# Group norm, selective scan, directional and deformable convolutions over eight images

A Trainium2 kernel in Tile, and a series of changes to it. Each change is traced through the code, then its result is given.

`layer0` cuts each of 8 images into 4 chunks of 1024 pixels. For every chunk it runs 16 scan steps: TensorE spreads `dt` and `u` into PSUM, ScalarE takes the exponential, VectorE scans, GpSimd weighs `hb` in place, and TensorE sums over the states. The preparation of later chunks and the ends of earlier ones are events keyed by step number; in one step they run in planning order, after that step's decay, carry, scan and weigh calls. Inside `tc.manual_schedule()` the written order is each engine's order, and small PSUM results, that of `norms` among them, share the single slot of tag `g`. The later layers keep the images in the two `X` tiles of the pool `big` for the directional convolutions, the offsets, the sampling and the final normalisation.

## The inputs

The reference program's inputs, by name, type and shape:

~~~text
x: float32 [8, 128, 64, 64]
L0_conv_conv_w: float32 [64, 64, 3, 3]
L0_conv_conv_b: float32 [64]
L0_conv_expand_w: float32 [64, 128]
L0_conv_concat_w: float32 [128, 64]
L0_conv_concat_b: float32 [64]
L0_conv_ln_g: float32 [64]
L0_conv_ln_b: float32 [64]
L0_conv_in_w: float32 [64, 256]
L0_conv_in_b: float32 [256]
L0_conv_conv1d_w: float32 [3, 128]
L0_conv_conv1d_b: float32 [128]
L0_conv_xproj_w: float32 [128, 36]
L0_conv_dt_w: float32 [4, 128]
L0_conv_dt_b: float32 [128]
L0_conv_A_log: float32 [128, 16]
L0_conv_D_ssm: float32 [128]
L0_conv_out_w: float32 [128, 64]
L0_conv_out_b: float32 [64]
L1_conv_w_down: float32 [128, 128, 9]
L1_conv_w_up: float32 [128, 128, 9]
L1_conv_w_right: float32 [128, 128, 9]
L1_conv_w_left: float32 [128, 128, 9]
L2_conv_w1: float32 [128, 128, 5, 1]
L2_conv_w3: float32 [128, 1, 3, 1]
L2_conv_w4: float32 [128, 3, 1, 8]
L3_conv_offset_w: float32 [27, 128, 3, 3]
L3_conv_offset_b: float32 [27]
L3_conv_dcn_w: float32 [128, 128, 3, 3]
L3_conv_dcn_b: float32 [128]
L3_conv_gamma: float32 [128]
L3_conv_beta: float32 [128]
~~~

## The kernel

This version passes the check below. Parts that the changes do not touch are left out, as marked.

~~~python
from contextlib import ExitStack
import numpy as np
import concourse.bass as bass
import concourse.tile as tile
from concourse import mybir
from concourse._compat import with_exitstack
from concourse.masks import make_identity
F32 = mybir.dt.float32
I32 = mybir.dt.int32
AF = mybir.ActivationFunctionType
ALU = mybir.AluOpType
PSUM = bass.MemoryType.PSUM
DRAM = bass.MemoryType.DRAM
P = 128
B, C, H, W = 8, 128, 64, 64
HW = H * W
NB2 = B // 2
GC, D, DI, N, R, KC = 64, 64, 128, 16, 4, 3
T = 512
TR = T // W
NCH = HW // T
KK = 9
SIDE = H + 3
NT = HW // P
@with_exitstack
def conv_preact_kernel(ctx: ExitStack, tc: tile.TileContext, a: dict, out: bass.AP):
    nc = tc.nc
    x_in = a["x"].rearrange("b c h w -> b c (h w)")
    y_out = out.rearrange("b c h w -> b c (h w)")
    const = ctx.enter_context(tc.tile_pool(name="const", bufs=1))
    small = ctx.enter_context(tc.tile_pool(name="small", bufs=2))
    dram = ctx.enter_context(tc.tile_pool(name="dram", bufs=1, space=DRAM))
    ident = const.tile([P, P], F32, name="ident")
    make_identity(nc, ident)
    gmat = const.tile([P, P], F32, name="gmat")
    nc.gpsimd.memset(gmat, 0.25)
    gview = gmat.rearrange("p (g q) -> p g q", q=4)
    nc.gpsimd.affine_select(
        out=gview, in_=gview, pattern=[[-4, 32], [0, 4]], compare_op=ALU.is_ge,
        fill=0.0, base=0, channel_multiplier=1,
    )
    nc.gpsimd.affine_select(
        out=gview, in_=gview, pattern=[[4, 32], [0, 4]], compare_op=ALU.is_ge,
        fill=0.0, base=3, channel_multiplier=-1,
    )
    eps = const.tile([P, 1], F32, name="eps")
    nc.gpsimd.memset(eps, 1e-5)
    x1d = [dram.tile([C, HW], F32, name=f"x1d{b}") for b in range(B)]
    x3d = [dram.tile([C, HW], F32, name=f"x3d{b}") for b in range(B)]
    tables = [dram.tile([SIDE * SIDE, 4 * C], F32, name=f"table{b}") for b in range(B)]
    def group_stats(src, psum, tag):
        st = small.tile([P, 8, 6], F32, name="gn_st")
        for i in range(8):
            nc.vector.bn_stats(st[:, i, :], src[:, i * 512 : (i + 1) * 512])
        mv = small.tile([P, 2], F32, name="gn_mv")
        nc.vector.bn_aggr(mv, st.rearrange("p a s -> p (a s)"))
        ps = psum.tile([P, 512], F32, tag=tag, name="gn_ps")
        nc.tensor.matmul(ps[:, 0:1], lhsT=gmat, rhs=mv[:, 0:1], start=True, stop=True)
        gm = small.tile([P, 1], F32, name="gn_mean")
        nc.vector.tensor_copy(gm, ps[:, 0:1])
        dm = small.tile([P, 1], F32, name="gn_dm")
        nc.vector.tensor_sub(dm, mv[:, 0:1], gm)
        vv = small.tile([P, 1], F32, name="gn_vv")
        nc.vector.scalar_tensor_tensor(vv, dm, dm, mv[:, 1:2], ALU.mult, ALU.add)
        nc.tensor.matmul(ps[:, 1:2], lhsT=gmat, rhs=vv, start=True, stop=True)
        sd = small.tile([P, 1], F32, name="gn_sd")
        nc.scalar.activation(sd, ps[:, 1:2], AF.Sqrt, bias=eps)
        rs = small.tile([P, 1], F32, name="gn_rs")
        nc.vector.reciprocal(rs, sd)
        return gm, rs
    def rows(ap):
        return ap.rearrange("p (r w) -> p r w", w=W)
    norm1 = const.tile([P, B, 2], F32, name="norm1")
    layer0(tc, a, ident, gmat, x_in, x1d, norm1)
    big = ctx.enter_context(tc.tile_pool(name="big", bufs=1))
    X = [big.tile([P, NB2, HW], F32, name=f"X{i}") for i in range(2)]
    def slot(b):
        return X[b // NB2][:, b % NB2, :]
# ... lines 79 to 84 left out
    layer2_and_samples(tc, a, ident, slot, x1d, x3d, tables, group_stats, rows)
    layer3(tc, a, ident, eps, slot, x3d, tables, y_out)
def layer0(tc, a, ident, gmat, x_in, x1d, norm1):
    nc = tc.nc
    CH = 2 * T
    CR = CH // W
    NCK = HW // CH
    with ExitStack() as ctx:
        wp = ctx.enter_context(tc.tile_pool(name="l0w", bufs=1))
        w2 = ctx.enter_context(tc.tile_pool(name="l0", bufs=2))
        pbc = ctx.enter_context(tc.tile_pool(name="l0bc", bufs=2, space=PSUM))
        py = ctx.enter_context(tc.tile_pool(name="l0y", bufs=1, space=PSUM))
        pcv = ctx.enter_context(tc.tile_pool(name="l0cv", bufs=2, space=PSUM))
        pg = ctx.enter_context(tc.tile_pool(name="l0g", bufs=1, space=PSUM))
        def load(name, shape, *parts):
            t = wp.tile(shape, F32, name=name)
            for sl, src in parts:
                nc.sync.dma_start(t[sl], src)
            return t
        ALL, LO, HI = slice(0, P), slice(0, 64), slice(64, P)
        both = lambda src: ((LO, src), (HI, src))
        expand_t = load("expand_t", [P, D], (ALL, a["expand_t"]))
        concat_w = load("concat_w", [P, D], (ALL, a["concat_w"]))
# ... lines 108 to 111 left out
        concat_b = load("concat_b", [P, 1], *both(a["concat_b"]))
        ln_g = load("ln_g", [P, 1], *both(a["ln_g"]))
        ln_b = load("ln_b", [P, 1], *both(a["ln_b"]))
        in_b = load("in_b", [DI, 2], (ALL, a["in_b"]))
        c1_w = load("c1_w", [DI, KC], (ALL, a["conv1d_w"]))
        c1_rows = load("c1_rows", [P, KC * DI], (ALL, a["conv1d_rows"].to_broadcast([P, KC * DI])))
        c1_b = load("c1_b", [DI, 1], (ALL, a["conv1d_b"]))
        dt_b = load("dt_b", [DI, 1], (ALL, a["dt_b"]))
        d_ssm = load("d_ssm", [DI, 1], (ALL, a["D_ssm"]))
        a_neg = load("a_neg", [DI, N], (ALL, a["A_log"]))
        conv = load("conv", [P, 9, GC], (HI, a["conv_w"]))
        out_w = load("out_w", [DI, D], (ALL, a["out_w"]))
        out_b = load("out_b", [P, 1], *both(a["out_b"]))
        bias = [
            load("bias0", [P, 1], (HI, a["conv_b"])),
            load("bias1", [P, 1], (LO, a["conv_b"])),
        ]
        with tc.manual_schedule():
            nc.scalar.preload_act_table_set("exp_and_others")
            nc.vector.tensor_add(bias[0][LO], out_b[LO], concat_b[LO])
            nc.vector.tensor_add(bias[1][HI], out_b[HI], concat_b[HI])
            eps = wp.tile([P, 1], F32, name="eps0")
            nc.gpsimd.memset(eps, 1e-5)
            def ps_g(name):
                return pg.tile([P, T], F32, tag="g", name=name)
            avg = wp.tile([P, P], F32, name="avg")
            nc.gpsimd.memset(avg, 0.0)
            nc.gpsimd.memset(avg[LO, 0:D], 1.0 / D)
            nc.gpsimd.memset(avg[HI, D:P], 1.0 / D)
            ps = ps_g("ps_ec")
            nc.tensor.matmul(ps[LO, 0:D], lhsT=expand_t, rhs=concat_w, start=True, stop=True)
            ec = wp.tile([D, D], F32, name="ec")
            nc.vector.tensor_copy(ec, ps[LO, 0:D])
            row = wp.tile([D, 1], F32, name="row")
            nc.vector.reduce_sum(row, ec, axis=mybir.AxisListType.X)
            nc.vector.tensor_scalar_mul(row, row, -1.0 / D)
            ecc = wp.tile([D, D], F32, name="ecc")
# ... lines 149 to 151 left out
            cbc = wp.tile([P, 1], F32, name="cbc")
# ... lines 153 to 160 left out
            w_k = wp.tile([P, KC, DI], F32, name="w_k")
# ... lines 162 to 164 left out
            b_xc = wp.tile([DI, KC], F32, name="b_xc")
# ... lines 166 to 171 left out
            w_dt = wp.tile([DI, DI], F32, name="w_dt")
            nc.vector.tensor_copy(w_dt, ps[:, 0:DI])
            w_bc = wp.tile([DI, 2, 8, N], F32, name="w_bc")
# ... lines 175 to 180 left out
            quad = wp.tile([P, 32], F32, name="quad")
# ... lines 182 to 184 left out
            m_u = wp.tile([P, 4, 8, N], F32, name="m_u")
# ... lines 186 to 188 left out
            m_dt = wp.tile([P, 4, 8, N], F32, name="m_dt")
# ... lines 190 to 192 left out
            m_y = wp.tile([P, 4, 32], F32, name="m_y")
# ... lines 194 to 202 left out
            def norms(mv, gm, rs, name):
# ... lines 204 to 206 left out
                dm = w2.tile([P, 2], F32, name=f"{name}_dm")
# ... lines 208 to 212 left out
                nc.tensor.matmul(ps[:, 0:1], lhsT=gmat, rhs=dm[:, 1:2], start=True, stop=True)
                nc.scalar.activation(dm[:, 0:1], ps[:, 0:1], AF.Ln, bias=eps)
                nc.scalar.activation(rs, dm[:, 0:1], AF.Exp, scale=-0.5)
            total = B * NCK
            norm0 = {}
            S = {}
            events = {}
            def at(when, what):
                events.setdefault(when, []).append(what)
            def plan_stats(b, t0):
                st = w2.tile([P, 8, 6], F32, name="st0")
                def part(i):
                    xs = w2.tile([P, T], F32, name="x_st")
                    nc.sync.dma_start(xs, x_in[b][:, i * T : (i + 1) * T])
                    at_next = lambda: nc.vector.bn_stats(st[:, i, :], xs)
                    return at_next
                def done():
                    mv = w2.tile([P, 2], F32, name="mv0")
                    nc.vector.bn_aggr(mv, st.rearrange("p a s -> p (a s)"))
                    gm = w2.tile([P, 1], F32, name="gm0")
                    rs = w2.tile([P, 1], F32, name="rs0")
                    norms(mv, gm, rs, "n0")
                    norm0[b] = gm, rs
                for i in range(8):
                    box = {}
                    at(t0 + 2 * i, lambda i=i, box=box: box.update(f=part(i)))
                    at(t0 + 2 * i + 3, lambda box=box: box["f"]())
                at(t0 + 19, done)
            def t_log(s):
                nc.scalar.activation(s["sq"], s["ps_v"], AF.Ln, bias=eps)
            def plan_chunk(c):
                b, g = c // NCK, c % NCK
                r0 = g * CR
                t0 = 16 * c
                s = S[c] = {}
                lo, hi = max(0, r0 - 1), min(H, r0 + CR + 1)
                first = lo - (r0 - 1)
                n_rows = hi - lo
                def load_x():
                    s["xr"] = w2.tile([P, CR + 2, W], F32, name="xr", bufs=4)
                    nc.sync.dma_start(
                        s["xr"][:, first : first + n_rows, :], x_in[b].rearrange("p (r w) -> p r w", w=W)[:, lo:hi, :]
                    )
                def normalize():
                    gm, rs = norm0[b]
                    s["xn"] = w2.tile([P, CR + 2, W], F32, name="xn", bufs=4)
                    sl = slice(first, first + n_rows)
                    nc.vector.tensor_scalar(s["xn"][:, sl, :], s["xr"][:, sl, :], gm, rs, ALU.subtract, ALU.mult)
                def half_x(h, rows=LO):
                    return s["xn"][rows, 1 + 8 * h : 9 + 8 * h, :].rearrange("p r w -> p (r w)")
                def t_product():
                    s["ps_t"] = ps_g("ps_t")
                    for h, sl in enumerate((LO, HI)):
                        nc.tensor.matmul(s["ps_t"][sl, :], lhsT=ecc, rhs=half_x(h), start=True, stop=True)
                def t_square():
                    s["tc"] = w2.tile([P, T], F32, name="tcen")
                    s["sq"] = w2.tile([P, T], F32, name="sq")
                    nc.scalar.activation(s["sq"], s["ps_t"], AF.Square, bias=cbc)
                    nc.scalar.activation(s["tc"], s["ps_t"], AF.Identity, bias=cbc)
                def t_var():
                    s["ps_v"] = ps_g("ps_var")
                    nc.tensor.matmul(s["ps_v"], lhsT=avg, rhs=s["sq"], start=True, stop=True)
                def t_rs():
                    nc.scalar.activation(s["sq"], s["sq"], AF.Exp, scale=-0.5)
                def t_norm():
                    q = s["q"] = w2.tile([P, KC - 1 + T], F32, name="q")
                    if g == 0:
                        nc.gpsimd.memset(q[LO, 0 : KC - 1], 0.0)
                    nc.gpsimd.tensor_mul(q[:, KC - 1 :], s["tc"], s["sq"])
                def t_edge():
                    q = s["q"]
                    if g:
                        nc.scalar.copy(q[LO, 0 : KC - 1], S[c - 1]["q"][HI, T:])
                    nc.scalar.copy(q[HI, 0 : KC - 1], q[LO, T:])
                def xs_product():
                    q = s["q"]
                    s["ps_x"] = [pcv.tile([P, T], F32, tag="cv", name="ps_x") for _ in range(2)]
                    for k in range(KC):
                        for h, sl in enumerate((LO, HI)):
                            nc.tensor.matmul(
                                s["ps_x"][h], lhsT=w_k[sl, k, :], rhs=q[sl, k : k + T],
                                start=(k == 0), stop=(k == KC - 1),
                            )
                def z_product():
                    q = s["q"]
                    s["ps_z"] = [pcv.tile([P, T], F32, tag="cv", name="ps_z") for _ in range(2)]
                    for h, sl in enumerate((LO, HI)):
                        nc.tensor.matmul(
                            s["ps_z"][h], lhsT=in_w[sl, DI:], rhs=q[sl, KC - 1 :], start=True, stop=True
                        )
                def xs_silu():
                    xc = s["xc"] = w2.tile([DI, 2, T], F32, name="xc", bufs=3)
                    for h in range(2):
                        ps = s["ps_x"][h]
                        edge = KC - 1 if g == 0 and h == 0 else 0
                        nc.scalar.activation(xc[:, h, edge:], ps[:, edge:], AF.Silu, bias=b_xc[:, 2:3])
                        for i in range(edge):
                            nc.scalar.activation(
                                xc[:, h, i : i + 1], ps[:, i : i + 1], AF.Silu, bias=b_xc[:, i : i + 1]
                            )
                def z_silu():
                    zs = s["zs"] = w2.tile([DI, 2, T], F32, name="zs", bufs=3)
                    for h in range(2):
                        nc.scalar.activation(zs[:, h], s["ps_z"][h], AF.Silu, bias=in_b[:, 1:2])
                    nc.scalar.preload_act_table_set("exp_and_others")
                def v_product(h):
                    s["ps_dt"] = ps_g("ps_v")
                    nc.tensor.matmul(s["ps_dt"], lhsT=w_dt, rhs=s["xc"][:, h], start=True, stop=True)
                def v_exp(h):
                    e = s["e", h] = w2.tile([DI, T], F32, name="e")
                    rv = s["rv", h] = w2.tile([DI, T], F32, name="rv")
                    nc.scalar.activation(e, s["ps_dt"], AF.Abs, bias=dt_b)
                    nc.scalar.activation(rv, s["ps_dt"], AF.Relu, bias=dt_b)
                    nc.scalar.activation(e, e, AF.Exp, scale=-1.0)
                def logs():
                    for h in range(2):
                        ln = s["ln", h] = w2.tile([DI, T], F32, name="ln")
                        nc.scalar.activation(ln, s["e", h], AF.Ln, bias=1.0)
                    if c + 1 < total:
                        t_log(S[c + 1])
                    nc.scalar.preload_act_table_set("exp_and_others")
                def v_round(h):
                    w = s["w", h] = w2.tile([DI, T], F32, name="w")
                    nc.vector.tensor_scalar(w, s["e", h], 1.0, 1.0, ALU.add, ALU.subtract)
                def v_sum(h):
                    if h == 0:
                        s["dt"] = w2.tile([DI, 2, T], F32, name="dt")
                        s["u"] = w2.tile([DI, 2, T], F32, name="u")
                    e, w = s["e", h], s["w", h]
                    nc.gpsimd.tensor_sub(w, e, w)
                    nc.gpsimd.tensor_add(w, w, s["ln", h])
                    nc.gpsimd.tensor_add(s["dt"][:, h], w, s["rv", h])
                    nc.gpsimd.tensor_mul(s["u"][:, h], s["dt"][:, h], s["xc"][:, h])
                def bc_product(i, h):
                    s["ps_bc"] = ps_g("ps_bc")
                    nc.tensor.matmul(
                        s["ps_bc"], lhsT=w_bc[:, i].rearrange("p d n -> p (d n)"), rhs=s["xc"][:, h],
                        start=True, stop=True,
                    )
                def bc_copy(i, h):
                    if i == 0:
                        s["bc", h] = w2.tile([P, 2, T], F32, name="bc", bufs=3)
                    nc.scalar.copy(s["bc", h][:, i], s["ps_bc"])
                def y_gate(h):
                    y = s["y", h] = w2.tile([DI, T], F32, name="y", bufs=3)
                    nc.vector.scalar_tensor_tensor(y, s["xc"][:, h], d_ssm, s["ps_y", h], ALU.mult, ALU.add)
                def y_mul(h):
                    y = s["y", h]
                    nc.gpsimd.tensor_mul(y, y, s["zs"][:, h])
                taps = [4] + [k for k in range(9) if k != 4]
                def conv_taps(ks):
                    if 4 in ks:
                        s["ps_c"] = [pcv.tile([P, T], F32, tag="cv", name="ps_c") for _ in range(2)]
                        for h, sl in enumerate((LO, HI)):
                            nc.tensor.matmul(s["ps_c"][h][sl], lhsT=ec, rhs=half_x(h), start=True, stop=False)
                    for k in ks:
                        dy, dx = k // 3 - 1, k % 3 - 1
                        for h, sl in enumerate((HI, LO)):
                            q0 = r0 + 8 * h
                            o0, o1 = max(0, -(q0 + dy)), min(TR, H - q0 - dy)
# ... lines 373 to 379 left out
                def y_product():
                    for h, sl in enumerate((LO, HI)):
                        nc.tensor.matmul(s["ps_c"][h][sl], lhsT=out_w, rhs=s["y", h], start=False, stop=True)
                def out_relu():
                    res = s["res"] = w2.tile([P, 2, T], F32, name="res")
                    ps = s["ps_c"]
                    nc.scalar.activation(res[:, 0], ps[0], AF.Relu, bias=bias[0])
                    nc.scalar.activation(res[HI, 1], ps[1][LO], AF.Relu, bias=bias[1][LO])
                    nc.scalar.activation(res[LO, 1], ps[1][HI], AF.Relu, bias=bias[1][HI])
                def out_add():
                    res = s["res"]
                    xr = s["xr"][:, 1 : 1 + CR, :].rearrange("p r w -> p (r w)")
                    res = res.rearrange("p h t -> p (h t)")
                    nc.gpsimd.tensor_add(res, res, xr)
                    nc.sync.dma_start(x1d[b][:, g * CH : (g + 1) * CH], res)
                def out_stats():
                    if g == 0:
                        s["st"] = w2.tile([P, 8, 6], F32, name="st1")
                    else:
                        s["st"] = S[c - 1]["st"]
                    for h in range(2):
                        nc.vector.bn_stats(s["st"][:, 2 * g + h, :], s["res"][:, h])
                    if g == NCK - 1:
                        mv = w2.tile([P, 2], F32, name="mv1")
                        nc.vector.bn_aggr(mv, s["st"].rearrange("p a s -> p (a s)"))
                        norms(mv, norm1[:, b, 0:1], norm1[:, b, 1:2], "n1")
                at(t0 - 33, load_x)
                at(t0 - 29, normalize)
                at(t0 - 26, t_product)
                at(t0 - 25, t_square)
                at(t0 - 24, t_var)
                if c == 0:
                    at(t0 - 23, lambda: t_log(s))
                at(t0 - 23, t_rs)
                at(t0 - 22, t_norm)
                at(t0 - 20, t_edge)
                at(t0 - 15, xs_product)
                at(t0 - 14, xs_silu)
                at(t0 - 14, z_product)
                at(t0 - 14, z_silu)
                for h in range(2):
                    at(t0 - 12 + h, lambda h=h: v_product(h))
                    at(t0 - 11 + h, lambda h=h: v_exp(h))
                    at(t0 - 10 + h, lambda h=h: v_round(h))
                    at(t0 - 6 + 2 * h, lambda h=h: v_sum(h))
                at(t0 - 7, logs)
                for i, h in ((0, 0), (1, 0), (0, 1), (1, 1)):
                    when = t0 - 5 + 2 * h + i
                    at(when, lambda i=i, h=h: bc_product(i, h))
                    at(when + 1, lambda i=i, h=h: bc_copy(i, h))
                for h in range(2):
                    at(t0 + 8 * h + 10, lambda h=h: y_gate(h))
                    at(t0 + 8 * h + 11, lambda h=h: y_mul(h))
                for i, ks in enumerate((taps[0:1], taps[1:3], taps[3:5], taps[5:7], taps[7:9])):
                    at(t0 + 22 + i, lambda ks=ks: conv_taps(ks))
                at(t0 + 26, y_product)
                at(t0 + 27, out_relu)
                at(t0 + 28, out_add)
                at(t0 + 33, out_stats)
            def where(i):
                return i // 16, i // 8 % 2, i // 2 % 4, 2 * (i % 2)
            steps = {}
            def spread(i, mask, src):
                c, h, r, j0 = where(i)
                for j in (0, 1):
                    q = slice(32 * (j0 + j), 32 * (j0 + j) + 32)
                    nc.tensor.matmul(
                        steps[i]["bc"][:, j, :],
                        lhsT=mask[q, r].rearrange("p d n -> p (d n)"),
                        rhs=S[c][src][q, h, :],
                        start=True, stop=True,
                    )
            def step_decay(i):
                steps[i] = {"bc": pbc.tile([P, 2, T], F32, name="bc_ps")}
                spread(i, m_dt, "dt")
                da = steps[i]["da"] = w2.tile([P, 2, T], F32, name="da")
                nc.scalar.activation(da, steps[i]["bc"], AF.Exp)
            def step_scan(i):
                c, h, r, j0 = where(i)
                s, st = S[c], steps[i]
                if r == 0 and j0 == 0:
                    s["carry", h] = w2.tile([P, 4, 4], F32, name="carry")
                nc.vector.tensor_mul(
                    st["bc"], st["bc"], s["bc", h][:, 0].unsqueeze(1).to_broadcast([P, 2, T])
                )
                hb = st["hb"] = w2.tile([P, 2, T], F32, name="hb", bufs=5)
                for j in (0, 1):
                    if h:
                        start = s["carry", 0][:, r, j0 + j : j0 + j + 1]
                    elif c % NCK:
                        start = S[c - 1]["carry", 1][:, r, j0 + j : j0 + j + 1]
                    else:
                        start = 0.0
                    nc.vector.tensor_tensor_scan(
                        hb[:, j, :], st["da"][:, j, :], st["bc"][:, j, :], start, ALU.mult, ALU.add
                    )
            def step_carry(i):
                c, h, r, j0 = where(i)
                nc.scalar.copy(S[c]["carry", h][:, r, j0 : j0 + 2], steps[i]["hb"][:, :, T - 1])
            def step_weigh(i):
                c, h, r, j0 = where(i)
                hb = steps[i]["hb"]
                nc.gpsimd.tensor_mul(hb, hb, S[c]["bc", h][:, 1].unsqueeze(1).to_broadcast([P, 2, T]))
            def round_sum(i):
                c, h, r, _ = where(i)
                if r == 0:
                    S[c]["ps_y", h] = py.tile([DI, T], F32, name="ps_y")
                for j in range(4):
                    nc.tensor.matmul(
                        S[c]["ps_y", h][32 * j : 32 * j + 32, :],
                        lhsT=m_y[:, r, :],
                        rhs=steps[i + j // 2]["hb"][:, j % 2, :],
                        start=(r == 0), stop=(r == 3),
                    )
            n_steps = 16 * total
            for c in range(total):
                plan_chunk(c)
                if c % NCK == 0:
                    plan_stats(c // NCK, 16 * c - 57)
            for i in range(min(events), n_steps + 40):
                if 0 <= i + 1 < n_steps:
                    step_decay(i + 1)
                if 0 <= i - 1 < n_steps:
                    step_carry(i - 1)
                if 0 <= i + 1 < n_steps:
                    spread(i + 1, m_u, "u")
                if 0 <= i < n_steps:
                    step_scan(i)
                if 0 <= i - 1 < n_steps:
                    step_weigh(i - 1)
                for what in events.pop(i, ()):
                    what()
                if i % 2 and 0 <= i - 3 < n_steps:
                    round_sum(i - 3)
def layer1(tc, a, X):
    nc = tc.nc
    K, PAD = 9, 4
    with ExitStack() as ctx:
        wp = ctx.enter_context(tc.tile_pool(name="l1w", bufs=1))
        pp = ctx.enter_context(tc.tile_pool(name="l1ps", bufs=2, space=PSUM))
        for name in ("w_down", "w_up", "w_right", "w_left"):
            w = wp.tile([P, K, P], F32, name=name)
# ... lines 522 to 527 left out
            for s in range(1, H):
                cur = H - 1 - s if reverse else s
                prev = cur + 1 if reverse else cur - 1
                for i, v in enumerate(views):
                    ps = pp.tile([P, NB2, W], F32, tag=f"ps{i}", name=f"ps{i}")
# ... lines 533 to 544 left out
def layer2_and_samples(tc, a, ident, slot, x1d, x3d, tables, group_stats, rows):
    nc = tc.nc
    with ExitStack() as ctx:
        wp = ctx.enter_context(tc.tile_pool(name="l2w", bufs=1))
        w2 = ctx.enter_context(tc.tile_pool(name="l2", bufs=2))
        pp = ctx.enter_context(tc.tile_pool(name="l2ps", bufs=4, space=PSUM))
        po = ctx.enter_context(tc.tile_pool(name="l2om", bufs=1, space=PSUM))
        w1 = wp.tile([P, 5, P], F32, name="w1")
        nc.sync.dma_start(w1, a["w1"])
        w3 = wp.tile([P, 3], F32, name="w3")
        nc.sync.dma_start(w3, a["w3"])
        w4s = wp.tile([P, 3, 8], F32, name="w4s")
        nc.sync.dma_start(w4s, a["w4"])
        w4 = wp.tile([P, 3, P], F32, name="w4")
# ... lines 559 to 563 left out
        offw = wp.tile([P, KK, 3 * KK], F32, name="offw")
        nc.sync.dma_start(offw, a["offset_w"])
        offb = wp.tile([3 * KK, 1], F32, name="offb")
        nc.sync.dma_start(offb, a["offset_b"])
        base_i = wp.tile([P, NT, 3, 3, 2], I32, name="base_i")
# ... lines 569 to 578 left out
        base = wp.tile([P, NT, 2 * KK], F32, name="base")
        nc.vector.tensor_copy(base, base_i.rearrange("p t i j c -> p t (i j c)"))
        zero = wp.tile([SIDE, 2, C], F32, name="zero")
# ... lines 582 to 596 left out
        t1 = wp.tile([P, H + 2, W], F32, name="t1")
        nc.gpsimd.memset(t1, 0.0)
        for b in range(B):
            xb = slot(b)
            x3b = rows(xb)
            for q in range(NCH):
                s = slice(q * T, q * T + T)
                x1 = w2.tile([P, T], F32, name="x1")
# ... lines 605 to 607 left out
            xf = w2.tile([P, HW], F32, tag="xn", name="xn2", bufs=1)
            nc.vector.tensor_scalar(xf, xb, gm, rs, ALU.subtract, ALU.mult)
            xn = rows(xf)
            for g in range(NCH):
                r0 = g * TR
                ps = pp.tile([P, TR, W], F32, tag="ps", name="ps_t1")
# ... lines 614 to 624 left out
            for g in range(NCH):
                r0 = g * TR
                t3 = w2.tile([P, TR, W], F32, name="t3")
# ... lines 628 to 633 left out
                ps = pp.tile([P, TR, W], F32, tag="ps", name="ps_t4")
# ... lines 635 to 649 left out
            xf = w2.tile([P, HW], F32, tag="xn", name="xn3", bufs=1)
# ... lines 651 to 653 left out
            for t0 in range(0, NT, 4):
                ps = pp.tile([P, 4, P], F32, tag="ps", name="ps_tok")
# ... lines 656 to 658 left out
                tok = w2.tile([P, 4, C], F32, name="tok")
# ... lines 660 to 668 left out
            om = w2.tile([P, NT, 3 * KK], F32, name="om", bufs=1)
            om_ps = [po.tile([P, NT // 2, 3 * KK], F32, tag=f"om{i}", name=f"om{i}") for i in range(2)]
            for g in range(NCH):
                r0 = g * TR
                ps = pp.tile([P, TR, W], F32, tag="ps", name="ps_off")[0 : 3 * KK]
# ... lines 674 to 684 left out
                omc = w2.tile([3 * KK, T], F32, name="omc")
                nc.scalar.activation(omc, ps.rearrange("p r w -> p (r w)"), AF.Identity, bias=offb)
                for j in range(4):
                    t = 4 * g + j
# ... lines 689 to 695 left out
            pos = w2.tile([P, NT, 2 * KK], F32, name="pos", bufs=1)
            nc.vector.tensor_add(pos, om[:, :, 0 : 2 * KK], base)
            nc.vector.tensor_scalar(pos, pos, -2.0, float(H), ALU.max, ALU.min)
            fi = w2.tile([P, NT, 2 * KK], I32, name="fi", bufs=1)
            nc.vector.tensor_copy(fi, pos)
            fl = w2.tile([P, NT, 2 * KK], F32, name="fl", bufs=1)
            nc.vector.tensor_copy(fl, fi)
            up = w2.tile([P, NT, 2 * KK], F32, name="up", bufs=1)
# ... lines 704 to 709 left out
            def yx(ap):
                v = ap.rearrange("p t (k c) -> p t k c", c=2)
                return v[:, :, :, 0], v[:, :, :, 1]
            idx, wgt = sample_views(xb)
            fy, fx = yx(fl)
            lin = w2.tile([P, NT, KK], F32, name="lin", bufs=1)
            nc.vector.scalar_tensor_tensor(lin, fy, float(SIDE), fx, ALU.mult, ALU.add)
            nc.vector.tensor_scalar_add(idx, lin, float(2 * SIDE + 2))
            mask = w2.tile([P, NT, KK], F32, name="mask", bufs=1)
            nc.scalar.activation(mask, om[:, :, 2 * KK :], AF.Sigmoid)
            for dy, wy in enumerate((yx(w_lo)[0], yx(w_hi)[0])):
                mw = w2.tile([P, NT, KK], F32, name="mw", bufs=1)
# ... lines 722 to 724 left out
def sample_views(xb):
    n = NT * KK
    idx = xb[:, 0:n].bitcast(I32).rearrange("p (t k) -> p t k", k=KK)
    wgt = xb[:, n : 5 * n].rearrange("p (t k q) -> p t k q", k=KK, q=4)
    return idx, wgt
def layer3(tc, a, ident, eps, slot, x3d, tables, y_out):
    nc = tc.nc
    PAIR = 2
    G3, WT = 3, 8
    with ExitStack() as ctx:
        wp = ctx.enter_context(tc.tile_pool(name="l3w", bufs=1))
        dcn_b = wp.tile([P, 1], F32, name="dcn_b")
        nc.sync.dma_start(dcn_b, a["dcn_b"])
        gamma = wp.tile([P, 1], F32, name="gamma")
        nc.sync.dma_start(gamma, a["gamma"])
        beta = wp.tile([P, 1], F32, name="beta")
        nc.sync.dma_start(beta, a["beta"])
        st = wp.tile([P, B * NCH, 6], F32, name="bn_st")
        with tc.tile_pool(name="l3m", bufs=1) as mp, tc.tile_pool(name="l3", bufs=2) as w2, tc.tile_pool(
            name="l3ps", bufs=2, space=PSUM
        ) as pp, tc.tile_pool(name="l3pr", bufs=1, space=PSUM) as pr_pool:
            dcn_w = mp.tile([P, KK, P], F32, name="dcn_w")
            nc.sync.dma_start(dcn_w, a["dcn_w"])
            views = {}
            def begin(b):
                idx0, wgt0 = sample_views(slot(b))
                idx = w2.tile([P, NT, KK], I32, name="idx")
                nc.vector.tensor_copy(idx, idx0)
                wgt = w2.tile([P, NT, KK, 4], F32, name="wgt")
                nc.scalar.copy(wgt, wgt0)
                views[b] = idx, wgt
            def sample(b, t, k0, wps, samp, col):
                idx, _ = views[b]
                got = w2.tile([P, G3, 4, C], F32, name="got", bufs=7)
# ... lines 759 to 765 left out
                prod = pr_pool.tile([P, 2, T], F32, name="prod")
                prod = prod[:, :, 0 : G3 * C].rearrange("p q (k c) -> p k q c", c=C)
                def weights(q0):
                    w = wps[:, t % WT, k0 : k0 + G3, q0 : q0 + 2]
                    return w.unsqueeze(3).to_broadcast([P, G3, 2, C])
# ... lines 771 to 774 left out
                ps = pp.tile([P, G3, P], F32, name="ps_s")
# ... lines 776 to 781 left out
            def convolve(b, t0, samp):
                ps = pp.tile([P, PAIR * P], F32, name="ps_o")
                for k in range(KK):
                    nc.tensor.matmul(
                        ps, lhsT=dcn_w[:, k, :], rhs=samp[:, k, :], start=(k == 0), stop=(k == KK - 1)
                    )
                nc.scalar.activation(
                    slot(b)[:, t0 * P : (t0 + PAIR) * P], ps, AF.Identity, bias=dcn_b
                )
            with tc.manual_schedule():
# ... lines 792 to 794 left out
                for b in range(B):
                    _, wgt = views[b]
                    for t0 in range(0, NT, PAIR):
                        if t0 == NT // 2 and b + 1 < B:
                            begin(b + 1)
                        if t0 % WT == 0:
                            wps = pp.tile([P, WT, KK, 4], F32, name="wps")
                            nc.scalar.copy(wps, wgt[:, t0 : t0 + WT, :, :])
                        samp = w2.tile([P, KK, PAIR * P], F32, name="samp")
# ... lines 804 to 809 left out
                        later.setdefault(step + 1, []).append(
                            lambda b=b, t0=t0, samp=samp: convolve(b, t0, samp)
                        )
                        if (t0 + PAIR) * P % T == 0:
                            g = (t0 + PAIR) * P // T - 1
                            later.setdefault(step + 4, []).append(
                                lambda b=b, g=g: nc.vector.bn_stats(
                                    st[:, b * NCH + g, :], slot(b)[:, g * T : (g + 1) * T]
                                )
# ... lines 819 to 822 left out
        mv = wp.tile([P, 2], F32, name="bn_mv")
        nc.vector.bn_aggr(mv, st.rearrange("p a s -> p (a s)"))
        sc = wp.tile([P, 1], F32, name="bn_sc")
        nc.scalar.activation(sc, mv[:, 1:2], AF.Sqrt, bias=eps)
        nc.vector.reciprocal(sc, sc)
        nc.vector.tensor_mul(sc, sc, gamma)
        with tc.tile_pool(name="l3e", bufs=4) as ep:
            E = 2 * T
            for b in range(B):
                for g in range(HW // E):
                    s = slice(g * E, (g + 1) * E)
                    x3 = ep.tile([P, E], F32, name="x3")
                    nc.sync.dma_start(x3, x3d[b][:, s])
                    v = slot(b)[:, s]
                    nc.vector.tensor_scalar(v, v, mv[:, 0:1], sc, ALU.subtract, ALU.mult)
                    nc.scalar.activation(v, v, AF.Identity, bias=beta)
                    nc.vector.scalar_tensor_tensor(v, v, 0.1, v, ALU.mult, ALU.max)
                    nc.gpsimd.tensor_add(x3, x3, v)
                    nc.scalar.dma_start(y_out[b][:, s], x3)
def layouts(i):
    col = lambda v: v.reshape(-1, 1)
    return {
        "x": i["x"],
# ... lines 846 to 879 left out
def kernel(**inputs):
# ... lines 881 to 884 left out
    for name, v in layouts({k: np.asarray(v) for k, v in inputs.items()}).items():
        v = np.ascontiguousarray(v)
        arrays[f"in_{name}"] = v
        args[name] = nc.dram_tensor(f"in_{name}", v.shape, mybir.dt.from_np(v.dtype), kind="ExternalInput").ap()
    out = nc.dram_tensor("out", (B, C, H, W), F32, kind="ExternalOutput").ap()
# ... lines 890 to 893 left out
~~~

## The check

Each version is built for the chip and then run in the instruction-level simulator with its race detector on. The run must end, and the outputs must be finite and agree with the reference within bounds. A version can fail by a data race (a PSUM bank conflict among them), a semaphore race, a deadlock, NaN or inf, wrong values, a read of memory that it has not written, or a refusal by the build. The simulator fills memory that was never written with NaN and refuses most reads of bytes that still belong to an earlier tile. Tile gives a tile its slot at its first write; tiles of one tag take their slots in the order in which the code first writes them, while other ready work may be reordered; a deadlock over slots is found when the kernel is built.

## Change 1, to the kernel above

~~~diff
--- before.py
+++ after.py
@@ -127,7 +127,7 @@
             load("bias1", [P, 1], (LO, a["conv_b"])),
         ]
         with tc.manual_schedule():
-            nc.scalar.preload_act_table_set("exp_and_others")
+            nc.scalar.preload_act_table_set("natural_log_exp_and_others")
             nc.vector.tensor_add(bias[0][LO], out_b[LO], concat_b[LO])
             nc.vector.tensor_add(bias[1][HI], out_b[HI], concat_b[HI])
             eps = wp.tile([P, 1], F32, name="eps0")
@@ -238,8 +238,6 @@
                     at(t0 + 2 * i, lambda i=i, box=box: box.update(f=part(i)))
                     at(t0 + 2 * i + 3, lambda box=box: box["f"]())
                 at(t0 + 19, done)
-            def t_log(s):
-                nc.scalar.activation(s["sq"], s["ps_v"], AF.Ln, bias=eps)
             def plan_chunk(c):
                 b, g = c // NCK, c % NCK
                 r0 = g * CR
@@ -273,6 +271,7 @@
                     s["ps_v"] = ps_g("ps_var")
                     nc.tensor.matmul(s["ps_v"], lhsT=avg, rhs=s["sq"], start=True, stop=True)
                 def t_rs():
+                    nc.scalar.activation(s["sq"], s["ps_v"], AF.Ln, bias=eps)
                     nc.scalar.activation(s["sq"], s["sq"], AF.Exp, scale=-0.5)
                 def t_norm():
                     q = s["q"] = w2.tile([P, KC - 1 + T], F32, name="q")
@@ -314,23 +313,18 @@
                     zs = s["zs"] = w2.tile([DI, 2, T], F32, name="zs", bufs=3)
                     for h in range(2):
                         nc.scalar.activation(zs[:, h], s["ps_z"][h], AF.Silu, bias=in_b[:, 1:2])
-                    nc.scalar.preload_act_table_set("exp_and_others")
+                    nc.scalar.preload_act_table_set("natural_log_exp_and_others")
                 def v_product(h):
                     s["ps_dt"] = ps_g("ps_v")
                     nc.tensor.matmul(s["ps_dt"], lhsT=w_dt, rhs=s["xc"][:, h], start=True, stop=True)
                 def v_exp(h):
                     e = s["e", h] = w2.tile([DI, T], F32, name="e")
                     rv = s["rv", h] = w2.tile([DI, T], F32, name="rv")
+                    ln = s["ln", h] = w2.tile([DI, T], F32, name="ln")
                     nc.scalar.activation(e, s["ps_dt"], AF.Abs, bias=dt_b)
                     nc.scalar.activation(rv, s["ps_dt"], AF.Relu, bias=dt_b)
                     nc.scalar.activation(e, e, AF.Exp, scale=-1.0)
-                def logs():
-                    for h in range(2):
-                        ln = s["ln", h] = w2.tile([DI, T], F32, name="ln")
-                        nc.scalar.activation(ln, s["e", h], AF.Ln, bias=1.0)
-                    if c + 1 < total:
-                        t_log(S[c + 1])
-                    nc.scalar.preload_act_table_set("exp_and_others")
+                    nc.scalar.activation(ln, e, AF.Ln, bias=1.0)
                 def v_round(h):
                     w = s["w", h] = w2.tile([DI, T], F32, name="w")
                     nc.vector.tensor_scalar(w, s["e", h], 1.0, 1.0, ALU.add, ALU.subtract)
@@ -351,7 +345,7 @@
                     )
                 def bc_copy(i, h):
                     if i == 0:
-                        s["bc", h] = w2.tile([P, 2, T], F32, name="bc", bufs=3)
+                        s["bc", h] = w2.tile([P, 2, T], F32, name="bc")
                     nc.scalar.copy(s["bc", h][:, i], s["ps_bc"])
                 def y_gate(h):
                     y = s["y", h] = w2.tile([DI, T], F32, name="y", bufs=3)
@@ -408,8 +402,6 @@
                 at(t0 - 26, t_product)
                 at(t0 - 25, t_square)
                 at(t0 - 24, t_var)
-                if c == 0:
-                    at(t0 - 23, lambda: t_log(s))
                 at(t0 - 23, t_rs)
                 at(t0 - 22, t_norm)
                 at(t0 - 20, t_edge)
@@ -421,8 +413,7 @@
                     at(t0 - 12 + h, lambda h=h: v_product(h))
                     at(t0 - 11 + h, lambda h=h: v_exp(h))
                     at(t0 - 10 + h, lambda h=h: v_round(h))
-                    at(t0 - 6 + 2 * h, lambda h=h: v_sum(h))
-                at(t0 - 7, logs)
+                    at(t0 - 9 + 2 * h, lambda h=h: v_sum(h))
                 for i, h in ((0, 0), (1, 0), (0, 1), (1, 1)):
                     when = t0 - 5 + 2 * h + i
                     at(when, lambda i=i, h=h: bc_product(i, h))
~~~

The change moves both logarithms into `t_rs` and `v_exp`, preloads `natural_log_exp_and_others`, runs `v_sum` earlier, and gives `bc` the pool's two buffers. Two things are to be checked: whether `bc_copy(0, 1)` can wait for its `bc` slot without holding up the `step_scan` and `step_weigh` work that frees it, and whether `v_sum` follows the writes of `e`, `w`, `ln` and `rv` for its half.

Chunk 1 has `t0 = 16`. Its half 0 writes a `bc` tile at step 12, and `bc_copy(0, 1)` writes the next at step 14. With two buffers the other slot holds chunk 0's half 1, which `step_weigh` reads through scan step 15. The weighing of step 14 is called in iteration 15. It overwrites `hb`, so it must follow `step_carry` of step 14, which reads `hb[:, :, T - 1]`. That carry is a `nc.scalar.copy` of iteration 15, written after the events of iteration 14.

ScalarE's queue is strict FIFO. `bc_copy(0, 1)` waits for the slot, the slot for `step_weigh` of step 14, that for its `step_carry`, and the carry stands behind `bc_copy(0, 1)`. The circle is closed. The unread `ps_bc` keeps the one `g` slot, so `bc_product(1, 1)` stops TensorE too.

`v_exp(h)` writes `e`, `rv` and `ln` at `t0 - 11` and `t0 - 10`, and `v_round(h)` writes `w` at `t0 - 10` and `t0 - 9`. `v_sum(h)` comes at `t0 - 9` and `t0 - 7`, after its half's writes, so that place holds. The kernel deadlocks over `bc`.

Verdict: it deadlocks.

Result: the version deadlocked.

~~~text
DeadlockException: Deadlock detected!
Tile x_st_756 (needed by I-757, InstDMACopy from kernel.py::226) is waiting for a slot of tag 'x_st' (without tag= or offset=, a tile's tag is its name) of pool 'l0' (bufs=2); all of that tag's slots are held by x_st_674, x_st_714.
Tile bc_693 (needed by I-694, InstTensorCopy from kernel.py::349) is waiting for a slot of tag 'bc' (without tag= or offset=, a tile's tag is its name) of pool 'l0' (bufs=2); all of that tag's slots are held by bc_368, bc_651.
Tile ps_bc_695 (needed by I-696, InstMatmult from kernel.py::342) is waiting for a slot of tag 'g' of pool 'l0g' (bufs=1); all of that tag's slots are held by ps_bc_672.
If the tiles on a line above must be live at the same time, raise bufs= for their tag or give some of them another tag.
  line 881, in kernel: with tile.TileContext(nc) as tc:
~~~

## Change 2, to the kernel above

This one passes the check and is taken as given; some later changes start from it.

~~~diff
--- before.py
+++ after.py
@@ -127,7 +127,7 @@
             load("bias1", [P, 1], (LO, a["conv_b"])),
         ]
         with tc.manual_schedule():
-            nc.scalar.preload_act_table_set("exp_and_others")
+            nc.scalar.preload_act_table_set("natural_log_exp_and_others")
             nc.vector.tensor_add(bias[0][LO], out_b[LO], concat_b[LO])
             nc.vector.tensor_add(bias[1][HI], out_b[HI], concat_b[HI])
             eps = wp.tile([P, 1], F32, name="eps0")
~~~

## Change 3, on top of change 2

~~~diff
--- before.py
+++ after.py
@@ -238,8 +238,6 @@
                     at(t0 + 2 * i, lambda i=i, box=box: box.update(f=part(i)))
                     at(t0 + 2 * i + 3, lambda box=box: box["f"]())
                 at(t0 + 19, done)
-            def t_log(s):
-                nc.scalar.activation(s["sq"], s["ps_v"], AF.Ln, bias=eps)
             def plan_chunk(c):
                 b, g = c // NCK, c % NCK
                 r0 = g * CR
@@ -273,6 +271,7 @@
                     s["ps_v"] = ps_g("ps_var")
                     nc.tensor.matmul(s["ps_v"], lhsT=avg, rhs=s["sq"], start=True, stop=True)
                 def t_rs():
+                    nc.scalar.activation(s["sq"], s["ps_v"], AF.Ln, bias=eps)
                     nc.scalar.activation(s["sq"], s["sq"], AF.Exp, scale=-0.5)
                 def t_norm():
                     q = s["q"] = w2.tile([P, KC - 1 + T], F32, name="q")
@@ -314,23 +313,18 @@
                     zs = s["zs"] = w2.tile([DI, 2, T], F32, name="zs", bufs=3)
                     for h in range(2):
                         nc.scalar.activation(zs[:, h], s["ps_z"][h], AF.Silu, bias=in_b[:, 1:2])
-                    nc.scalar.preload_act_table_set("exp_and_others")
+                    nc.scalar.preload_act_table_set("natural_log_exp_and_others")
                 def v_product(h):
                     s["ps_dt"] = ps_g("ps_v")
                     nc.tensor.matmul(s["ps_dt"], lhsT=w_dt, rhs=s["xc"][:, h], start=True, stop=True)
                 def v_exp(h):
                     e = s["e", h] = w2.tile([DI, T], F32, name="e")
                     rv = s["rv", h] = w2.tile([DI, T], F32, name="rv")
+                    ln = s["ln", h] = w2.tile([DI, T], F32, name="ln")
                     nc.scalar.activation(e, s["ps_dt"], AF.Abs, bias=dt_b)
                     nc.scalar.activation(rv, s["ps_dt"], AF.Relu, bias=dt_b)
                     nc.scalar.activation(e, e, AF.Exp, scale=-1.0)
-                def logs():
-                    for h in range(2):
-                        ln = s["ln", h] = w2.tile([DI, T], F32, name="ln")
-                        nc.scalar.activation(ln, s["e", h], AF.Ln, bias=1.0)
-                    if c + 1 < total:
-                        t_log(S[c + 1])
-                    nc.scalar.preload_act_table_set("exp_and_others")
+                    nc.scalar.activation(ln, e, AF.Ln, bias=1.0)
                 def v_round(h):
                     w = s["w", h] = w2.tile([DI, T], F32, name="w")
                     nc.vector.tensor_scalar(w, s["e", h], 1.0, 1.0, ALU.add, ALU.subtract)
@@ -351,7 +345,7 @@
                     )
                 def bc_copy(i, h):
                     if i == 0:
-                        s["bc", h] = w2.tile([P, 2, T], F32, name="bc", bufs=3)
+                        s["bc", h] = w2.tile([P, 2, T], F32, name="bc")
                     nc.scalar.copy(s["bc", h][:, i], s["ps_bc"])
                 def y_gate(h):
                     y = s["y", h] = w2.tile([DI, T], F32, name="y", bufs=3)
@@ -408,8 +402,6 @@
                 at(t0 - 26, t_product)
                 at(t0 - 25, t_square)
                 at(t0 - 24, t_var)
-                if c == 0:
-                    at(t0 - 23, lambda: t_log(s))
                 at(t0 - 23, t_rs)
                 at(t0 - 22, t_norm)
                 at(t0 - 20, t_edge)
@@ -421,8 +413,7 @@
                     at(t0 - 12 + h, lambda h=h: v_product(h))
                     at(t0 - 11 + h, lambda h=h: v_exp(h))
                     at(t0 - 10 + h, lambda h=h: v_round(h))
-                    at(t0 - 6 + 2 * h, lambda h=h: v_sum(h))
-                at(t0 - 7, logs)
+                    at(t0 - 9 + 2 * h, lambda h=h: v_sum(h))
                 for i, h in ((0, 0), (1, 0), (0, 1), (1, 1)):
                     when = t0 - 5 + 2 * h + i
                     at(when, lambda i=i, h=h: bc_product(i, h))
@@ -435,7 +426,7 @@
                 at(t0 + 26, y_product)
                 at(t0 + 27, out_relu)
                 at(t0 + 28, out_add)
-                at(t0 + 33, out_stats)
+                at(t0 + 31, out_stats)
             def where(i):
                 return i // 16, i // 8 % 2, i // 2 % 4, 2 * (i % 2)
             steps = {}
@@ -495,7 +486,7 @@
             for c in range(total):
                 plan_chunk(c)
                 if c % NCK == 0:
-                    plan_stats(c // NCK, 16 * c - 57)
+                    plan_stats(c // NCK, 16 * c - 33 - 20)
             for i in range(min(events), n_steps + 40):
                 if 0 <= i + 1 < n_steps:
                     step_decay(i + 1)
~~~

The change moves both logarithms into `t_rs` and `v_exp`, runs `v_sum` earlier, gives `bc` two buffers, and shifts `plan_stats` and `out_stats`. Two things are to be checked: whether `norms`, at its new steps, can take the single `g` slot without blocking the `bc_copy` that frees it, and whether `bc_copy(0, 1)` gets a `bc` slot without blocking the reads that release it.

`plan_stats` for image 1 now starts at 64 - 53 = 11, so `done` calls `norms` at step 30. There chunk 2, with `t0 = 32`, has just run `bc_product(1, 1)`, whose `ps_bc` holds the one `g` slot until `bc_copy(1, 1)` at step 31. The `Ln` of `norms` would stand before that copy on ScalarE and wait for a matmul that needs the slot. This is a fault, but step 30 is never reached.

At step 14 chunk 1's `bc_copy(0, 1)` writes a new `bc` tile. Its half 0 took one of the two slots at step 12; the other holds chunk 0's half 1, which `step_weigh` reads through scan step 15. The weighing of step 14, in iteration 15, overwrites `hb` and must follow the read by `step_carry` of step 14. That carry is a ScalarE copy of iteration 15, behind `bc_copy(0, 1)` in a strict FIFO.

So the copy waits for the slot, the slot for the weighing, the weighing for the carry, and the carry for the copy. `bc_product(1, 1)` meanwhile waits for `g`. Step 14 deadlocks first.

Verdict: it deadlocks.

Result: the version deadlocked.

~~~text
DeadlockException: Deadlock detected!
Tile x_st_750 (needed by I-751, InstDMACopy from kernel.py::226) is waiting for a slot of tag 'x_st' (without tag= or offset=, a tile's tag is its name) of pool 'l0' (bufs=2); all of that tag's slots are held by x_st_668, x_st_708.
Tile bc_687 (needed by I-688, InstTensorCopy from kernel.py::349) is waiting for a slot of tag 'bc' (without tag= or offset=, a tile's tag is its name) of pool 'l0' (bufs=2); all of that tag's slots are held by bc_368, bc_646.
Tile ps_bc_689 (needed by I-690, InstMatmult from kernel.py::342) is waiting for a slot of tag 'g' of pool 'l0g' (bufs=1); all of that tag's slots are held by ps_bc_666.
If the tiles on a line above must be live at the same time, raise bufs= for their tag or give some of them another tag.
  line 881, in kernel: with tile.TileContext(nc) as tc:
~~~

## Change 4, on top of change 2

~~~diff
--- before.py
+++ after.py
@@ -28,6 +28,7 @@
     x_in = a["x"].rearrange("b c h w -> b c (h w)")
     y_out = out.rearrange("b c h w -> b c (h w)")
     const = ctx.enter_context(tc.tile_pool(name="const", bufs=1))
+    big = ctx.enter_context(tc.tile_pool(name="big", bufs=1))
     small = ctx.enter_context(tc.tile_pool(name="small", bufs=2))
     dram = ctx.enter_context(tc.tile_pool(name="dram", bufs=1, space=DRAM))
     ident = const.tile([P, P], F32, name="ident")
@@ -238,8 +239,6 @@
                     at(t0 + 2 * i, lambda i=i, box=box: box.update(f=part(i)))
                     at(t0 + 2 * i + 3, lambda box=box: box["f"]())
                 at(t0 + 19, done)
-            def t_log(s):
-                nc.scalar.activation(s["sq"], s["ps_v"], AF.Ln, bias=eps)
             def plan_chunk(c):
                 b, g = c // NCK, c % NCK
                 r0 = g * CR
@@ -273,6 +272,7 @@
                     s["ps_v"] = ps_g("ps_var")
                     nc.tensor.matmul(s["ps_v"], lhsT=avg, rhs=s["sq"], start=True, stop=True)
                 def t_rs():
+                    nc.scalar.activation(s["sq"], s["ps_v"], AF.Ln, bias=eps)
                     nc.scalar.activation(s["sq"], s["sq"], AF.Exp, scale=-0.5)
                 def t_norm():
                     q = s["q"] = w2.tile([P, KC - 1 + T], F32, name="q")
@@ -314,23 +314,18 @@
                     zs = s["zs"] = w2.tile([DI, 2, T], F32, name="zs", bufs=3)
                     for h in range(2):
                         nc.scalar.activation(zs[:, h], s["ps_z"][h], AF.Silu, bias=in_b[:, 1:2])
-                    nc.scalar.preload_act_table_set("exp_and_others")
+                    nc.scalar.preload_act_table_set("natural_log_exp_and_others")
                 def v_product(h):
                     s["ps_dt"] = ps_g("ps_v")
                     nc.tensor.matmul(s["ps_dt"], lhsT=w_dt, rhs=s["xc"][:, h], start=True, stop=True)
                 def v_exp(h):
                     e = s["e", h] = w2.tile([DI, T], F32, name="e")
                     rv = s["rv", h] = w2.tile([DI, T], F32, name="rv")
+                    ln = s["ln", h] = w2.tile([DI, T], F32, name="ln")
                     nc.scalar.activation(e, s["ps_dt"], AF.Abs, bias=dt_b)
                     nc.scalar.activation(rv, s["ps_dt"], AF.Relu, bias=dt_b)
                     nc.scalar.activation(e, e, AF.Exp, scale=-1.0)
-                def logs():
-                    for h in range(2):
-                        ln = s["ln", h] = w2.tile([DI, T], F32, name="ln")
-                        nc.scalar.activation(ln, s["e", h], AF.Ln, bias=1.0)
-                    if c + 1 < total:
-                        t_log(S[c + 1])
-                    nc.scalar.preload_act_table_set("exp_and_others")
+                    nc.scalar.activation(ln, e, AF.Ln, bias=1.0)
                 def v_round(h):
                     w = s["w", h] = w2.tile([DI, T], F32, name="w")
                     nc.vector.tensor_scalar(w, s["e", h], 1.0, 1.0, ALU.add, ALU.subtract)
@@ -408,8 +403,6 @@
                 at(t0 - 26, t_product)
                 at(t0 - 25, t_square)
                 at(t0 - 24, t_var)
-                if c == 0:
-                    at(t0 - 23, lambda: t_log(s))
                 at(t0 - 23, t_rs)
                 at(t0 - 22, t_norm)
                 at(t0 - 20, t_edge)
@@ -421,8 +414,7 @@
                     at(t0 - 12 + h, lambda h=h: v_product(h))
                     at(t0 - 11 + h, lambda h=h: v_exp(h))
                     at(t0 - 10 + h, lambda h=h: v_round(h))
-                    at(t0 - 6 + 2 * h, lambda h=h: v_sum(h))
-                at(t0 - 7, logs)
+                    at(t0 - 9 + 2 * h, lambda h=h: v_sum(h))
                 for i, h in ((0, 0), (1, 0), (0, 1), (1, 1)):
                     when = t0 - 5 + 2 * h + i
                     at(when, lambda i=i, h=h: bc_product(i, h))
~~~

The change opens an additional, earlier pool named `big`, moves both logarithms into `t_rs` and `v_exp`, and runs `v_sum` earlier. Two things are to be checked: whether the second `big` pool still gives `X` its space beside the one opened first, and whether `t_rs` reads each `ps_v` in full before the next tile of tag `g` is written.

After `layer0` returns, `big = ctx.enter_context(tc.tile_pool(name="big", bufs=1))` binds the name again, and the next line calls `big.tile([P, NB2, HW], F32, ...)` twice. Each tile is 4 x 4096 x 4 bytes, 64 KiB per partition, and both belong to the second pool. Since neither is taken from the first pool, opening the first pool claims no bytes of its own. `layer0`'s pools closed with its own `ExitStack`, so `X` has its 128 KiB.

`t_var` writes `ps_v` at `t0 - 24`. At `t0 - 23` `t_rs` reads all 512 columns with `Ln` into `sq`, then runs `Exp`. The next user of `g` is `norms` from `done`, which falls on `t0 - 22`, or the previous chunk's `bc_product(0, 0)` at `t0 - 21`; for chunk 0 it is its own `v_product(0)` at -12. Its first write waits for the slot, which is released after that `Ln`; the `Ln` takes no new slot, and all that it waits for is written before that next tile, so no circle forms.

`v_sum(h)` at `t0 - 9` and `t0 - 7` follows `v_exp(h)` at `t0 - 11` and `t0 - 10` and `v_round(h)` at `t0 - 10` and `t0 - 9`, so its inputs are written.

Verdict: it passes the check.

Result: the version passed the check.

## Change 5, on top of change 4

~~~diff
--- before.py
+++ after.py
@@ -28,7 +28,6 @@
     x_in = a["x"].rearrange("b c h w -> b c (h w)")
     y_out = out.rearrange("b c h w -> b c (h w)")
     const = ctx.enter_context(tc.tile_pool(name="const", bufs=1))
-    big = ctx.enter_context(tc.tile_pool(name="big", bufs=1))
     small = ctx.enter_context(tc.tile_pool(name="small", bufs=2))
     dram = ctx.enter_context(tc.tile_pool(name="dram", bufs=1, space=DRAM))
     ident = const.tile([P, P], F32, name="ident")
@@ -272,7 +271,6 @@
                     s["ps_v"] = ps_g("ps_var")
                     nc.tensor.matmul(s["ps_v"], lhsT=avg, rhs=s["sq"], start=True, stop=True)
                 def t_rs():
-                    nc.scalar.activation(s["sq"], s["ps_v"], AF.Ln, bias=eps)
                     nc.scalar.activation(s["sq"], s["sq"], AF.Exp, scale=-0.5)
                 def t_norm():
                     q = s["q"] = w2.tile([P, KC - 1 + T], F32, name="q")
~~~

The change removes the early `big` pool and the `Ln` activation from `t_rs`, leaving its `Exp`. Two things are to be checked: whether `sq` holds the logarithm of the variance in `ps_v` when `t_rs` applies `Exp` with scale -0.5, and whether the remaining `big` pool is open before `X` takes its tiles.

In the version it starts from, `t_rs` holds the two halves of a reciprocal root: `Ln` of `ps_v` plus `eps` into `sq`, then `Exp` with `scale=-0.5`. Without the first line, `sq` still holds what `t_square` wrote at `t0 - 25`, the square of `ps_t` plus `cbc` for each element. `t_var`'s average over 64 channels lands in `ps_v` and goes unread. `t_rs` therefore yields exp(-0.5 x²). For a centred value of 3 and a variance of 4 it gives 0.011 where 0.5 is due.

`t_norm` multiplies `s["tc"]` by this factor into `q`, which feeds `xs_product` and `z_product`. It does so in all 32 chunks, since `t_rs` is planned for each. The unread `ps_v` gives up its `g` slot once its matmul is done, so nothing blocks, and exp of a value not above zero stays finite.

The remaining `big` line stands after the call of `layer0` and directly before `X = [big.tile(...`. It enters the kernel's `ctx`, so the pool is open in time and that place holds. The normalisation is wrong everywhere, and the output leaves its bounds.

Verdict: it gives wrong values.

Result: the version gave wrong values.

~~~text
output 0 (8, 128, 64, 64): relative error 9.950e-01 (under 2e-2 is asked for); farthest at (6, 13, 54, 27): 19.386310577392578 for 158080.359375
~~~

## Change 6, to the kernel above

~~~diff
--- before.py
+++ after.py
@@ -351,7 +351,7 @@
                     )
                 def bc_copy(i, h):
                     if i == 0:
-                        s["bc", h] = w2.tile([P, 2, T], F32, name="bc", bufs=3)
+                        s["bc", h] = w2.tile([P, 2, T], F32, name="bc")
                     nc.scalar.copy(s["bc", h][:, i], s["ps_bc"])
                 def y_gate(h):
                     y = s["y", h] = w2.tile([DI, T], F32, name="y", bufs=3)
~~~

The change drops `bufs=3` from the `bc` tile in `bc_copy`, so that it takes the two buffers of its pool. Two things are to be checked: whether `bc_copy(0, 1)` can wait for the previous chunk's last `step_weigh` without blocking work that this read needs, and whether the `g` slot held by `ps_bc` meanwhile is needed by nothing on that path.

Chunk 1 has `t0 = 16`: its half 0 takes one of the two `bc` slots at step 12. The other holds chunk 0's half 1, read by `step_weigh` for scan steps 8 to 15. `bc_copy(0, 1)` asks for that slot at step 14. The weighing of step 14 is called in iteration 15 and multiplies `hb` in place, so it must follow `step_carry` of step 14, which reads `hb[:, :, T - 1]`. That carry is a `nc.scalar.copy` of iteration 15, written after the events of iteration 14.

ScalarE is a strict FIFO. The copy waits for the slot, the slot for `step_weigh` of step 14, the weighing for `step_carry`, and `step_carry` stands behind the copy. No member can move.

`ps_bc` of half 1, written at step 13, keeps the only `g` slot, so `bc_product(1, 1)` halts TensorE at step 14. The `spread` calls for scan step 15 come earlier in that iteration; TensorE's halt follows from the circle. The kernel deadlocks over `bc`.

Verdict: it deadlocks.

Result: the version deadlocked.

~~~text
DeadlockException: Deadlock detected!
Tile x_st_758 (needed by I-759, InstDMACopy from kernel.py::226) is waiting for a slot of tag 'x_st' (without tag= or offset=, a tile's tag is its name) of pool 'l0' (bufs=2); all of that tag's slots are held by x_st_676, x_st_716.
Tile bc_695 (needed by I-696, InstTensorCopy from kernel.py::355) is waiting for a slot of tag 'bc' (without tag= or offset=, a tile's tag is its name) of pool 'l0' (bufs=2); all of that tag's slots are held by bc_369, bc_653.
Tile ps_bc_697 (needed by I-698, InstMatmult from kernel.py::348) is waiting for a slot of tag 'g' of pool 'l0g' (bufs=1); all of that tag's slots are held by ps_bc_674.
If the tiles on a line above must be live at the same time, raise bufs= for their tag or give some of them another tag.
  line 890, in kernel: with tile.TileContext(nc) as tc:
~~~

## Change 7, to the kernel above

~~~diff
--- before.py
+++ after.py
@@ -435,7 +435,7 @@
                 at(t0 + 26, y_product)
                 at(t0 + 27, out_relu)
                 at(t0 + 28, out_add)
-                at(t0 + 33, out_stats)
+                at(t0 + 31, out_stats)
             def where(i):
                 return i // 16, i // 8 % 2, i // 2 % 4, 2 * (i % 2)
             steps = {}
@@ -495,7 +495,7 @@
             for c in range(total):
                 plan_chunk(c)
                 if c % NCK == 0:
-                    plan_stats(c // NCK, 16 * c - 57)
+                    plan_stats(c // NCK, 16 * c - 33 - 20)
             for i in range(min(events), n_steps + 40):
                 if 0 <= i + 1 < n_steps:
                     step_decay(i + 1)
~~~

The change runs `out_stats` two steps earlier and starts `plan_stats` four steps later, which moves both calls of `norms`. Two things are to be checked: whether `norms` in `done` and `out_stats` can take the single `g` slot without standing ahead of the `bc_copy` that frees it, and whether `norm0` is written before `normalize` uses it for each batch entry.

For image 1, `plan_stats` starts at 16 x 4 - 33 - 20 = 11, so `done` calls `norms` at step 30. Chunk 2 has `t0 = 32` and was planned earlier, so at step 30 its `bc_copy(0, 1)` and `bc_product(1, 1)` come first. The product leaves `ps_bc` in the single `g` slot, and its reader `bc_copy(1, 1)` comes at step 31. The matmul of `norms` needs that slot, and the `Ln` that reads its result is placed on ScalarE at step 30, before `bc_copy(1, 1)`.

ScalarE's queue is strict FIFO. The matmul waits for the slot, the slot for `bc_copy(1, 1)`, that copy for the `Ln` ahead of it, and the `Ln` for the matmul. The circle is closed. `out_stats` of chunk 3 makes the same circle at 48 + 31 = 79, where it precedes chunk 5's `bc_copy(1, 1)`; step 30 comes first.

`done` for image b falls on 64b - 34 and `normalize` of its first chunk on 64b - 29, five steps later, so `norm0` is set in time. The kernel deadlocks over `g`.

Verdict: it deadlocks.

Result: the version deadlocked.

~~~text
DeadlockException: Deadlock detected!
Tile ps_gn_1082 (needed by I-1083, InstMatmult from kernel.py::205) is waiting for a slot of tag 'g' of pool 'l0g' (bufs=1); all of that tag's slots are held by ps_bc_1076.
If the tiles on a line above must be live at the same time, raise bufs= for their tag or give some of them another tag.
  line 890, in kernel: with tile.TileContext(nc) as tc:
~~~
